# A change to a kernel

A Trainium2 kernel in raw Bass. Each change is traced through the code before it is run; then its result is given, and at the end why.

## The inputs

From the reference program:

~~~python
kernel_name = 'mk_decoder_postln_d1_seqx_r4_81af96'
~~~

The reference program's inputs, by name, type and shape:

~~~text
x: float32 [4, 512, 512]
ctx_2048: float32 [4, 512, 512]
L0_attn_W_K: float32 [16, 128, 512]
L0_attn_W_Q: float32 [16, 128, 512]
L0_attn_W_V: float32 [16, 128, 512]
L0_attn_W_O: float32 [512, 2048]
L0_xattn_gamma: float32 []
L0_ffn_W_g: float32 [2048, 512]
L0_ffn_W_u: float32 [2048, 512]
L0_ffn_W_d: float32 [512, 2048]
~~~

## The kernel

This version passes the check below. Parts that the changes do not touch are left out, as marked.

~~~python
import math
from contextlib import ExitStack
import numpy as np
import concourse.bass as bass
from concourse import mybir
F32 = mybir.dt.float32
F32R = mybir.dt.float32r
BF16 = mybir.dt.bfloat16
ALU = mybir.AluOpType
ACT = mybir.ActivationFunctionType
AX = mybir.AxisListType
P = 128
B, S, D = 4, 512, 512
H, DH = 16, 128
XH, XD = 8, 64
HID = 2048
NT = S // P
NC = D // P
NHT = HID // P
SPLIT = ((0, 0), (0, 1), (1, 0))
# ... lines 21 to 25 left out
class Norm:
    def __init__(self, ctx, nc, name):
        sb = lambda n, shape: ctx.enter_context(nc.sbuf_tensor(f"{name}_{n}", shape, F32))
# ... lines 29 to 32 left out
        sem = lambda n: ctx.enter_context(nc.semaphore(f"{name}_{n}"))
# ... lines 34 to 38 left out
def wait_apart(eng, k, sem, value):
    if not isinstance(value, int):
        if eng.engine not in k.wait_value:
            k.wait_value[eng.engine] = eng.alloc_register("wait_value")
        eng.reg_mov(k.wait_value[eng.engine], value)
        value = k.wait_value[eng.engine]
    eng.wait_ge(k.ready, 1)
    eng.wait_ge(sem, value)
def start_at_one(nc, k, *sems):
    for sem in sems:
        nc.vector.memset(k.unused[:, k.started:k.started + 1], 0.0).then_inc(sem, 1)
        k.started += 1
# ... lines 51 to 54 left out
        last = nc.vector.bn_stats(norm.stats[:, t, :], x)
# ... lines 56 to 58 left out
        last = nc.vector.bn_aggr(norm.mv[:, t, :], norm.stats[:, t, :])
# ... lines 60 to 65 left out
        last = nc.vector.tensor_scalar(outs[t], x, norm.mv[:, t, 0:1], norm.rstd[:, t:t + 1],
                                       ALU.subtract, ALU.mult)
# ... lines 68 to 71 left out
def attention(nc, x_in, wk, wq, wv, wo, wg, wu, wd, acc, wT_ffn, k, norm):
# ... lines 73 to 100 left out
    NPAIR = P * NT * (NT + 1) // 2
    S_BANK = [(0, 0), (0, P), (1, 0), (2, 0)]
    PT_GROUPS = [(0,), (1,), (2, 3)]
    with ExitStack() as ctx:
        sb = lambda n, shape, dt=F32: ctx.enter_context(nc.sbuf_tensor(n, shape, dt))
        sem = lambda n: ctx.enter_context(nc.semaphore(n))
        xT = [sb(f"xT_{p}", [P, NC, B * S], F32R) for p in ("hi", "lo")]
        raw = {n: sb(f"raw_{n}", [P, D]) for n in ("wk", "wq", "wv", "wo")}
        wT = {n: [sb(f"{n}T_{p}", [P, D], F32R) for p in ("hi", "lo")] for n in raw}
        kT = [sb(f"kT_{p}", [P, S], F32R) for p in ("hi", "lo")]
        qT = [sb(f"qT_{p}", [P, S], F32R) for p in ("hi", "lo")]
        vT = sb("vT", [P, S])
        v = [sb(f"v_{p}", [P, S], F32R) for p in ("hi", "lo")]
        probs = sb("probs", [P, NPAIR])
        raw_ffn = sb("raw_ffn", [P, 2, D])
        sign_ffn = sb("sign_ffn", [P, 2, D], BF16)
        pT = [sb(f"pT_{p}", [P, NPAIR], F32R) for p in ("hi", "lo")]
        zT = [sb(f"zT_{p}", [P, S], F32R) for p in ("hi", "lo")]
        low = sb("neg_max", [P, 2, NT])
        total = sb("prob_sum", [P, 2, NT])
        recip = sb("prob_recip", [P, 2, NT])
        banks = [ctx.enter_context(nc.psum_tensor(f"attn_bank{i}", [P, 512], F32)) for i in range(8)]
        proj_bank, score_bank, o_bank, z_bank = banks[0:2], banks[2:5], banks[5:7], banks[7]
# ... lines 124 to 131 left out
        scores_full, logits_ready, exp_done = sem("scores_full"), sem("logits_ready"), sem("exp_done")
        recip_ready = sem("recip_ready")
        pt_full, pt_hi, pt_lo = sem("pt_full"), sem("pt_hi"), sem("pt_lo")
        z_full, z_hi, z_lo = sem("z_full"), sem("z_hi"), sem("z_lo")
# ... lines 136 to 143 left out
        def wait_bank(pe, h, b, name, last):
            i = ORDER[last].index((b, name)) - 2
            if i >= 0:
                pb, pn = ORDER[last][i]
                if pn in WHOLE:
                    pe.wait_ge(proj_hi, full_count(h, pb, pn, last))
                else:
                    pe.wait_ge(proj_lo, lo_count(h, pb, pn, last))
            else:
                pe.wait_ge(proj_lo, h * LO_HEAD + (LO_START + i + 1))
        dest = {"k": kT, "q": qT, "v": v, **wT}
        with nc.Block() as block:
            @block.sync
            def _(sp):
# ... lines 158 to 176 left out
                def next_ffn(h, last):
                    sp.wait_ge(signed, h * 2 + 1)
                    load_d(h)
                    if not last:
                        sp.wait_ge(signed, h * 2 + 2)
                        load_gu(h + 1)
                load_gu(0)
                with sp.Fori(0, H - 2) as h:
                    next_ffn(h, False)
                    sp.wait_ge(proj_full, full_count(h, 2, "wv", False))
                    for n, w in (("wk", wk), ("wq", wq), ("wv", wv)):
                        sp.dma_start(raw[n][:], w[bass.ds(h + 2, 1), :, :].rearrange("o h d -> (o h) d")).then_inc(qkv_loaded, 16)
                    sp.wait_ge(proj_full, full_count(h, B - 1, "wo", False))
                    sp.dma_start(raw["wo"][:].rearrange("p (c f) -> p c f", f=DH),
                                 wo_v[:, :, bass.ds((h + 2) * DH, DH)]).then_inc(wo_loaded, 16)
# ... lines 192 to 198 left out
            def _(pe):
# ... lines 200 to 216 left out
                def scores():
                    for t in range(NT):
                        bank, col = S_BANK[t]
# ... lines 220 to 222 left out
                        if t > 0:
                            last.then_inc(scores_full, 1)
# ... lines 225 to 253 left out
                def step(h, b, last):
                    more = not (last and b == B - 1)
                    nb = (b + 1) % B
# ... lines 257 to 263 left out
                    pe.wait_ge(exp_done, i * NT + NT)
                    for g, js in enumerate(PT_GROUPS):
                        for j in js:
                            for t in range(j, NT):
                                at = pt_at[j] - pt_at[js[0]] + (t - j) * P
                                lt = nc.tensor.transpose(score_bank[g][:, at:at + P],
                                                         probs[:, s_at[t] + j * P:s_at[t] + (j + 1) * P], k.ident[:])
                        lt.then_inc(pt_full, 1)
# ... lines 272 to 279 left out
                    if b < 2:
# ... lines 281 to 283 left out
                        bank = bank_of(b, name, last)[:].bitcast(BF16)
                        for m in range((2, 1)[b]):
                            for c in range(NC):
                                at = (m * NC + c) * P
                                lt = nc.tensor.transpose(bank[:, at:at + P], sign_ffn[:, m, c * P:(c + 1) * P], k.ident16[:])
                        lt.then_inc(proj_full, 1)
# ... lines 290 to 295 left out
                    for j in range(NT):
                        if j < len(PT_GROUPS):
                            pe.wait_ge(pt_lo, i * len(PT_GROUPS) + (j + 1))
# ... lines 299 to 303 left out
                    last_mm.then_inc(z_full, 1)
# ... lines 305 to 328 left out
            def _(act):
                def hi(out, bank, cols, done):
                    nc.scalar.copy(out, bank[:, 0:cols]).then_inc(done, 1)
                def exps(i, par):
                    for t in range(NT):
                        cols = slice(s_at[t], s_at[t] + (t + 1) * P)
                        act.wait_ge(logits_ready, i * NT + (t + 1))
                        nc.scalar.activation(probs[:, cols], probs[:, cols], ACT.Exp, bias=low[:, par, t:t + 1], scale=-1.0,
                                             accum_out=total[:, par, t:t + 1]).then_inc(exp_done, 1)
# ... lines 338 to 349 left out
                def step(h, b, last):
                    more = not (last and b == B - 1)
                    i = h * B + b
                    if b < 2:
                        act.wait_ge(ffn_loaded, h * 48 + (32, 48)[b])
                        if b == 1:
                            act.wait_ge(proj_full, full_count(h, 0, "ffn_gu", last))
                        n = (2, 1)[b]
                        nc.scalar.activation(sign_ffn[:, 0:n, :], raw_ffn[:, 0:n, :], ACT.Sign).then_inc(signed, 1)
                    if more:
                        group(h, b, "k", last)
                        group(h, b, "q", last)
                    for g, js in enumerate(PT_GROUPS):
                        act.wait_ge(pt_full, i * len(PT_GROUPS) + (g + 1))
                        cols = sum(P * (NT - j) for j in js)
                        hi(pT[0][:, pt_at[js[0]]:pt_at[js[0]] + cols], score_bank[g], cols, pt_hi)
                    if more:
                        group(h, b, "vT", last)
                    if b == 2 and not last:
                        for name in ("wk", "wq", "wv"):
                            group(h, b, name, last)
                    if b == 0:
                        act.wait_ge(proj_full, full_count(h, b, "ffn_gu", last))
                        bank = bank_of(b, "ffn_gu", last)[:].bitcast(BF16).rearrange("p (m c f) -> p m c f", m=2, f=P)
                        nc.scalar.copy(gT[:, :, bass.ds(h * P, P)], bank[:, 0, :, :])
                        nc.scalar.copy(uT[:, :, bass.ds(h * P, P)], bank[:, 1, :, :]).then_inc(proj_hi, 1)
                    if b == 1:
                        act.wait_ge(proj_full, full_count(h, b, "ffn_d", last))
                        nc.scalar.copy(dT[:, bass.ds(h * D, D)], bank_of(b, "ffn_d", last)[:].bitcast(BF16)[:, 0:D]).then_inc(proj_hi, 1)
                    act.wait_ge(z_full, i + 1)
                    hi(zT[0][:], z_bank, S, z_hi)
                    if more:
                        exps(i + 1, (b + 1) % 2)
                        group(h, b, "v", last)
                    if b == B - 1 and not last:
                        group(h, b, "wo", last)
                with act.Fori(0, H - 1) as h:
                    for b in range(B):
                        step(h, b, False)
                for b in range(B):
                    step(H - 1, b, True)
            @block.vector
            def _(dve):
                def lo(parts, bank, at, cols, done):
                    nc.vector.tensor_tensor(parts[1][:, at:at + cols], bank[:, 0:cols], parts[0][:, at:at + cols].bitcast(F32),
                                            ALU.subtract).then_inc(done, 1)
                def rows_of_scores(i, par):
                    for t in range(NT):
                        bank, col = S_BANK[t]
                        wait_apart(dve, k, scores_full, i * 3 + (bank + 1))
                        n = (t + 1) * P
                        nc.vector.tensor_tensor_reduce(
                            out=probs[:, s_at[t]:s_at[t] + n], in0=score_bank[bank][:, col:col + n],
                            in1=k.mask[:, S - n:S], scale=-SCALE, scalar=3.0e38, op0=ALU.add, op1=ALU.min,
                            accum_out=low[:, par, t:t + 1]).then_inc(logits_ready, 1)
                start_at_one(nc, k, o_added)
                for t in range(B * NT):
                    dve.wait_ge(xt_hi, t + 1)
                    cols = slice(t * P, (t + 1) * P)
                    nc.vector.tensor_tensor(xT[1][:, :, cols], X_BANK[t % len(X_BANK)][:].rearrange("p (c n) -> p c n", n=P),
                                            xT[0][:, :, cols].bitcast(F32), ALU.subtract).then_inc(xt_lo, 1)
                for n, name in enumerate(START):
                    if name == "v":
                        rows_of_scores(0, 0)
                    if name != "vT":
                        dve.wait_ge(proj_hi, n + 1)
                        lo(dest[name], proj_bank[n % 2], 0, 512, proj_lo)
                def group(h, b, name, last):
                    dve.wait_ge(proj_hi, full_count(h, b, name, last))
                    lo(dest[name], bank_of(b, name, last), 0, 512, proj_lo)
                def step(h, b, last):
                    more = not (last and b == B - 1)
                    i = h * B + b
                    par = b % 2
                    if more:
                        group(h, b, "k", last)
                        group(h, b, "q", last)
                    dve.wait_ge(exp_done, i * NT + NT)
                    nc.vector.reciprocal(recip[:, par, :], total[:, par, :]).then_inc(recip_ready, 1)
                    for g, js in enumerate(PT_GROUPS):
                        dve.wait_ge(pt_hi, i * len(PT_GROUPS) + (g + 1))
                        lo(pT, score_bank[g], pt_at[js[0]], sum(P * (NT - j) for j in js), pt_lo)
                    if b == 2 and not last:
                        for name in ("wk", "wq", "wv"):
                            group(h, b, name, last)
                    dve.wait_ge(z_hi, i + 1)
                    lo(zT, z_bank, 0, S, z_lo)
                    if more:
                        rows_of_scores(i + 1, (b + 1) % 2)
                    dve.wait_ge(recip_ready, i + 1)
                    for t in range(NT):
                        dve.wait_ge(o_full, i * NT + (t + 1))
                        nc.vector.scalar_tensor_tensor(out=acc[:, b * NT + t, :], in0=O_BANK[t][:], scalar=recip[:, par, t:t + 1],
                                                       in1=acc[:, b * NT + t, :], op0=ALU.mult, op1=ALU.add).then_inc(o_added, 1)
                    if more:
                        group(h, b, "v", last)
                    if b == B - 1 and not last:
                        group(h, b, "wo", last)
                    if last:
                        dve.wait_ge(o_added, i * NT + (NT + 1))
                        tiles = [acc[:, b * NT + t, :] for t in range(NT)]
                        norm_stats(nc, dve, k, norm, tiles, LN_EPS, b, first=(b == 0))
                        norm_apply(nc, dve, norm, tiles, tiles, b)
                with dve.Fori(0, H - 1) as h:
                    for b in range(B):
                        step(h, b, False)
                for b in range(B):
# ... lines 457 to 482 stand in the diff
        x_hi, x_lo = sem("xn_hi"), sem("xn_lo")
        vt_full, vt_hi, vt_lo = sem("xvt_full"), sem("xvt_hi"), sem("xvt_lo")
        scores_full, max_ready, exp_done = sem("xscores_full"), sem("xmax_ready"), sem("xexp_done")
# ... lines 486 to 518 stand in the diff
                    nc.gpsimd.tensor_scalar(cp[par][0][:], twice[par][:], 1.0, 1.0, ALU.mult, ALU.mult).then_inc(cp_hi, 1)
# ... lines 520 to 707 stand in the diff
    with ExitStack() as ctx:
        sb = lambda n, shape, dt=F32: ctx.enter_context(nc.sbuf_tensor(n, shape, dt))
        sem = lambda n: ctx.enter_context(nc.semaphore(n))
        wdT = sb("wdT_f32r", [P, NHT * D], F32R)
        xhat = sb("xhat", [P, NT, D])
        scaled = sb("scaled", [P, NT, D])
        xq = sb("xq", [P, NT, D], BF16)
        xqT = sb("xqT", [P, NC, S], BF16)
        amax = sb("amax", [P, NT])
        steps = sb("levels_per_unit", [P, NT])
        step_next = sb("quant_step_next", [P, NT])
        step_now = sb("quant_step_now", [P, NT])
        spread = sb("spread_step", [P, NT, P])
        row_step = sb("row_step", [P, S])
        gate = [sb(f"gate{i}", [P, S]) for i in range(2)]
        silu = [sb(f"silu{i}", [P, S]) for i in range(2)]
        prod = [sb(f"prod{i}", [P, S]) for i in range(2)]
        pT = [[sb(f"prod{i}_{p}", [P, S], F32R) for p in ("hi", "lo")] for i in range(2)]
        g_bank = [ctx.enter_context(nc.psum_tensor(f"g_bank{i}", [P, 512], F32)) for i in range(2)]
        u_bank = [ctx.enter_context(nc.psum_tensor(f"u_bank{i}", [P, 512], F32)) for i in range(2)]
        y_bank = [ctx.enter_context(nc.psum_tensor(f"y_bank{i}", [P, 512], F32)) for i in range(4)]
        amax_ready, steps_a, steps_ready, scaled_ready, spread_ready = (
            sem("amax_ready"), sem("quant_recip"), sem("steps_ready"), sem("scaled_ready"), sem("spread_ready"))
        wd_ready = sem("wd_ready")
        xq_ready, step_kept = sem("xq_ready"), sem("step_kept")
        row_full, row_ready = sem("row_full"), sem("row_ready")
        xqt_full, xqt_ready = sem("xqt_full"), sem("xqt_ready")
        gu_full, gate_ready, silu_ready, prod_ready = sem("gu_full"), sem("gate_ready"), sem("silu_ready"), sem("prod_ready")
        p_hi, p_lo, down_done = sem("p_hi"), sem("p_lo"), sem("down_done")
        y_full, y_added, stored = sem("y_full"), sem("y_added"), sem("stored")
        N2_STATS, N2_APPLY, NQ_STATS, NQ_APPLY, STEPS, SCALED, QUANTISE, SPREAD = 3, 5, 6, 8, 9, 10, 11, 12
        N3_STATS, N3_APPLY = 0, 2
        X_BANKS = (g_bank[0], u_bank[0])
        def tiles_of(b):
            return [acc[:, bass.ds(b * NT + t, 1), :].rearrange("p o d -> p (o d)") for t in range(NT)]
        with nc.Block() as block:
            @block.sync
            def _(sp):
                with sp.Fori(0, B) as b:
                    sp.wait_ge(norm3.done, b + 1)
                    sp.dma_start(out_v[:, bass.ds(b * NT, NT), :], acc[:, bass.ds(b * NT, NT), :]).then_inc(stored, 16)
                sp.wait_ge(stored, 16 * B)
            @block.gpsimd
            def _(pool):
                def split_lo(b, t):
                    i = t % 2
                    pool.wait_ge(p_hi, b * NHT + (t + 1))
                    nc.gpsimd.tensor_tensor(pT[i][1][:], prod[i][:], pT[i][0][:].bitcast(F32), ALU.subtract).then_inc(p_lo, 1)
                norm_gpsimd(nc, pool, norm2, k.minus_half, 0)
                norm_gpsimd(nc, pool, norm_q, k.minus_half, 0)
                def batch(b, first, last):
                    for t in range(NHT):
                        if t == N3_STATS and not first:
                            norm_gpsimd(nc, pool, norm3, k.minus_half, b - 1)
                        split_lo(b, t)
                        if t == N2_STATS - 1 and not last:
                            norm_gpsimd(nc, pool, norm2, k.minus_half, b + 1)
                        if t == NQ_STATS - 1 and not last:
                            norm_gpsimd(nc, pool, norm_q, k.minus_half, b + 1)
                batch(0, True, False)
                with pool.Fori(1, B - 1) as b:
                    batch(b, False, False)
                batch(B - 1, False, True)
                norm_gpsimd(nc, pool, norm3, k.minus_half, B - 1)
            @block.tensor
            def _(pe):
                def turn_x(b, first):
# ... lines 775 to 777 left out
                    for c in range(NC):
                        bank = X_BANKS[c // 2][:].bitcast(BF16)
                        for t in range(NT):
                            at = c % 2 * S + t * P
                            last = nc.tensor.transpose(bank[:, at:at + P], xq[:, t, c * P:(c + 1) * P], k.ident16[:])
# ... lines 783 to 815 left out
                def batch(b, first, last):
                    pe.wait_ge(xqt_ready, b * 2 + 2)
                    pe.wait_ge(row_ready, b + 1)
                    gate_up(b, 0)
                    gate_up(b, 1)
                    for t in range(NHT):
                        if t + 2 < NHT:
                            gate_up(b, t + 2)
                        if t == NHT - 2 and not last:
                            turn_x(b + 1, False)
                        down(b, t, first)
                        if t == NHT - 2 and not last:
                            spread_steps(b + 1)
# ... lines 829 to 833 left out
            def _(act):
                def keep_xqT(b):
                    for c in range(2):
                        act.wait_ge(xqt_full, b * 2 + (c + 1))
                        nc.scalar.copy(xqT[:, 2 * c:2 * c + 2, :],
                                       X_BANKS[c][:].bitcast(BF16).rearrange("p (c n) -> p c n", n=S)).then_inc(xqt_ready, 1)
                def keep_steps(b):
                    act.wait_ge(row_full, b + 1)
                    nc.scalar.copy(row_step[:], g_bank[0][:]).then_inc(row_ready, 1)
                for t in range(NHT):
                    nc.scalar.copy(wdT[:, t * D:(t + 1) * D], dT[:, t * D:(t + 1) * D]).then_inc(wd_ready, 1)
                keep_xqT(0)
                keep_steps(0)
                def hi(b, t):
# ... lines 848 to 851 left out
                    nc.scalar.copy(pT[i][0][:], prod[i][:]).then_inc(p_hi, 1)
                def batch(b, last):
                    for t in range(NHT):
                        i = t % 2
                        act.wait_ge(gate_ready, b * NHT + (t + 1))
                        nc.scalar.activation(silu[i][:], gate[i][:], ACT.Silu).then_inc(silu_ready, 1)
                        if t >= 1:
                            hi(b, t - 1)
                    if not last:
                        keep_xqT(b + 1)
                    hi(b, NHT - 1)
                    if not last:
                        keep_steps(b + 1)
# ... lines 865 to 868 left out
            def _(dve):
# ... lines 870 to 880 left out
                def quant_steps(b, first):
# ... lines 882 to 884 left out
                    nc.vector.tensor_reduce(amax[:], xhat[:], AX.X, ALU.max, apply_absolute_value=True).then_inc(amax_ready, 1)
                    dve.wait_ge(amax_ready, b + 1)
                    nc.vector.tensor_scalar(step_next[:], amax[:], 1.0 / 127.0, None, ALU.mult)
                    nc.vector.reciprocal(steps[:], amax[:]).then_inc(steps_a, 1)
                    dve.wait_ge(steps_a, b + 1)
                    nc.vector.tensor_scalar(steps[:], steps[:], 127.0, None, ALU.mult).then_inc(steps_ready, 1)
# ... lines 891 to 924 left out
                def product(b, t):
# ... lines 926 to 929 left out
                    nc.vector.tensor_tensor(prod[i][:], u_bank[i][:], silu[i][:], ALU.mult).then_inc(prod_ready, 1)
                def batch(b, first, last):
# ... lines 932 to 936 left out
                    for t in range(NHT):
                        i = t % 2
                        dve.wait_ge(gu_full, b * NHT + (t + 1))
                        nc.vector.tensor_tensor(gate[i][:], g_bank[i][:], row_step[:], ALU.mult).then_inc(gate_ready, 1)
# ... lines 941 to 967 left out
                    for t in range(NT):
                        dve.wait_ge(y_full, b * NT + (t + 1))
                        nc.vector.scalar_tensor_tensor(out=tiles[t], in0=y_bank[t][:], scalar=step_now[:, t:t + 1],
                                                       in1=tiles[t], op0=ALU.mult, op1=ALU.add).then_inc(y_added, 1)
# ... lines 972 to 977 left out
class Constants:
    def __init__(self, ctx, nc):
        sb = lambda n, shape, dt=F32: ctx.enter_context(nc.sbuf_tensor(n, shape, dt))
        self.ident = sb("ident", [P, P])
# ... lines 982 to 1004 left out
def decoder_layer(nc, x, context, wk, wq, wv, wo, gamma, wg, wu, wd, out):
    with ExitStack() as ctx:
        acc = ctx.enter_context(nc.sbuf_tensor("acc", [P, B * NT, D], F32))
# ... lines 1008 to 1033 left out
~~~

## The check

Each version is built for the chip and then run in the instruction-level simulator with its race detector on. The run must end, and the outputs must be finite and agree with the reference within bounds. A version can fail by a data race, a semaphore race, a deadlock, NaN or inf, wrong values, a read of memory that it has not written, or a refusal by the build. The simulator fills memory that was never written with NaN and refuses most reads of bytes that still belong to an earlier tile.

## Change 1, to the kernel above

~~~diff
--- before.py
+++ after.py
@@ -457,26 +457,29 @@
                     step(H - 1, b, True)
                 dve.wait_ge(norm.done, B)
 def cross_attention(nc, ctx_in, gamma_in, acc, k):
+    S_AHEAD, PT_AHEAD = 10, 2
     ctx_v = ctx_in.rearrange("b (t p) d -> p (b t) d", p=P)
     XSCALE = 1.0 / math.sqrt(XD)
+    ITEMS, UNITS = B * XH, B * XH * NT
+    PAIRS = XH // 2
     with ExitStack() as ctx:
         sb = lambda n, shape, dt=F32: ctx.enter_context(nc.sbuf_tensor(n, shape, dt))
         sem = lambda n: ctx.enter_context(nc.semaphore(n))
         gamma = sb("gamma", [P, 1])
-        nat = sb("ctx_rows", [P, NT, D])
+        nat = sb("ctx_rows", [P, PAIRS, D])
         twice = [sb(f"ctx_twice{i}", [P, D]) for i in range(2)]
-        val = [sb(f"val_{p}", [P, NT, NT, 4, XD], F32R) for p in ("hi", "lo")]
+        val = [sb(f"val_{p}", [P, NT, PAIRS, 4, XD], F32R) for p in ("hi", "lo")]
         xs = [sb(f"xs{i}", [P, D], F32R) for i in range(2)]
         cp = [[sb(f"cp{i}_{p}", [P, D], F32R) for p in ("hi", "lo")] for i in range(2)]
-        probs = [sb(f"xprobs{i}", [P, NT, S]) for i in range(2)]
+        probs = [sb(f"xprobs{i}", [P, NT, S]) for i in range(4)]
         pT = [sb(f"xpT_{p}", [P, NT, S], F32R) for p in ("hi", "lo")]
-        negmax = sb("xneg_max", [P, 2, NT])
-        total = sb("xprob_sum", [P, 2, NT])
-        recip = sb("xprob_recip", [P, 2, NT])
-        banks = [ctx.enter_context(nc.psum_tensor(f"x_bank{i}", [P, 512], F32)) for i in range(7)]
-        pt_bank, score_bank, z_bank = banks[0:4], banks[4:6], banks[6]
+        negmax = sb("xneg_max", [P, 4, NT])
+        total = sb("xprob_sum", [P, 4, NT])
+        recip = sb("xprob_recip", [P, 4, NT])
+        banks = [ctx.enter_context(nc.psum_tensor(f"x_bank{i}", [P, 512], F32)) for i in range(8)]
+        pt_bank, score_bank, z_bank = banks[0:4], banks[4:6], banks[6:8]
         gamma_loaded = sem("gamma_loaded")
-        nat_loaded = sem("ctx_loaded")
+        nat_loaded = [sem(f"ctx_loaded{p}") for p in range(PAIRS)]
         twice_loaded = [sem(f"ctx_twice_loaded{i}") for i in range(2)]
         zeroed = sem("x_zeroed")
         cp_hi, cp_ready = sem("cp_hi"), sem("cp_ready")
@@ -486,33 +489,67 @@
         recip_ready, probs_ready = sem("xrecip_ready"), sem("xprobs_ready")
         pt_full, pt_hi, pt_lo = sem("xpt_full"), sem("xpt_hi"), sem("xpt_lo")
         z_full, z_added = sem("xz_full"), sem("xz_added")
+        def ahead(b, h, d):
+            return b + (h + d) // XH, (h + d) % XH
+        def exists(n, limit):
+            return not isinstance(n, int) or 0 <= n < limit
+        def wait_count(eng, sem, value):
+            if not isinstance(value, int) or value > 0:
+                eng.wait_ge(sem, value)
+        def values_follow(b, h):
+            return h % 2 == 1 and exists(b + 1, B)
+        def s_slot(u):
+            return u + u // (2 * NT)
+        def v_slot(pair):
+            return s_slot(2 * NT * pair + 2 * NT - 1) + 1
+        assert s_slot(XH * NT) % 2 == 0
+        def batches(eng, step):
+            for h in range(XH):
+                step(-1, h)
+            with eng.Fori(0, B - 1) as b:
+                for h in range(XH):
+                    step(b, h)
+            for h in range(XH):
+                step(B - 1, h)
         with nc.Block() as block:
             @block.sync
             def _(sp):
-                sp.dma_start(gamma[:], gamma_in[None, :].to_broadcast([P, 1])).then_inc(gamma_loaded, 16)
                 def load_twice(b, h):
                     for half in range(2):
                         sp.dma_start(twice[h % 2][half * XD:(half + 1) * XD, :],
                                      ctx_in[bass.ds(b, 1), h * XD:(h + 1) * XD, :].rearrange("o r d -> (o r) d")).then_inc(twice_loaded[h % 2], 16)
+                def load_values(b, pair):
+                    sp.dma_start(nat[:, pair, :], ctx_v[:, bass.ds(b * NT + pair, 1), :].rearrange("p o d -> p (o d)")).then_inc(nat_loaded[pair], 16)
                 load_twice(0, 0)
-                sp.dma_start(nat[:], ctx_v[:, 0:NT, :]).then_inc(nat_loaded, 16)
+                for pair in range(2):
+                    load_values(0, pair)
                 load_twice(0, 1)
-                def batch(b, last):
+                for pair in range(2, PAIRS):
+                    load_values(0, pair)
+                sp.dma_start(gamma[:], gamma_in[None, :].to_broadcast([P, 1])).then_inc(gamma_loaded, 16)
+                for pair in range(PAIRS):
+                    sp.wait_ge(vt_full, pair + 1)
+                    load_values(1, pair)
+                def step(b, h):
+                    m = b * XH + h
+                    nb, nh = ahead(b, h, 6)
+                    if exists(m + 6, ITEMS) and exists(m + 4, ITEMS):
+                        wait_count(sp, cp_ready, m + 5)
+                        load_twice(nb, nh)
+                    if h % 2 == 1 and not isinstance(b, int):
+                        sp.wait_ge(vt_full, (b + 1) * PAIRS + (h // 2 + 1))
+                        load_values(b + 2, h // 2)
+                for h in range(XH):
+                    step(-1, h)
+                with sp.Fori(0, B - 2) as b:
                     for h in range(XH):
-                        if not (last and h + 2 >= XH):
-                            sp.wait_ge(cp_ready, b * XH + (h + 1))
-                            load_twice(b if h + 2 < XH else b + 1, (h + 2) % XH)
-                        if h == 0 and not last:
-                            sp.wait_ge(vt_full, b * NT + NT)
-                            sp.dma_start(nat[:], ctx_v[:, bass.ds((b + 1) * NT, NT), :]).then_inc(nat_loaded, 16)
-                with sp.Fori(0, B - 1) as b:
-                    batch(b, False)
-                batch(B - 1, True)
+                        step(b, h)
+                for h in range(XH):
+                    step(B - 2, h)
+                for h in range(XH):
+                    step(B - 1, h)
             @block.gpsimd
             def _(pool):
-                for p in range(2):
-                    last = nc.gpsimd.memset(val[p][:].bitcast(F32), 0.0)
-                last.then_inc(zeroed, 1)
                 def split_context(b, h):
                     par = h % 2
                     wait_apart(pool, k, twice_loaded[par], b * (16 * XH) + 32 * (h // 2 + 1))
@@ -520,188 +557,176 @@
                     pool.wait_ge(cp_hi, b * XH + (h + 1))
                     nc.gpsimd.tensor_tensor(cp[par][1][:], twice[par][:], cp[par][0][:].bitcast(F32),
                                             ALU.subtract).then_inc(cp_ready, 1)
-                def normalise(m, par):
-                    wait_apart(pool, k, recip_ready, m + 1)
-                    for t in range(NT):
-                        nc.gpsimd.tensor_scalar(probs[par][:, t, :], probs[par][:, t, :], recip[:, par, t:t + 1], 1.0,
-                                                ALU.mult, ALU.mult).then_inc(probs_ready, 1)
-                split_context(0, 0)
-                split_context(0, 1)
-                normalise(0, 0)
-                pool.wait_ge(scores_full, NT)
-                split_context(0, 2)
-                def step(b, h, last):
+                def step(b, h):
                     m = b * XH + h
-                    if not (last and h == XH - 1):
-                        normalise(m + 1, (h + 1) % 2)
-                    if not (last and h + 3 >= XH):
-                        wait_apart(pool, k, scores_full, m * NT + 2 * NT)
-                        split_context(b if h + 3 < XH else b + 1, (h + 3) % XH)
-                with pool.Fori(0, B - 1) as b:
-                    for h in range(XH):
-                        step(b, h, False)
-                for h in range(XH):
-                    step(B - 1, h, True)
+                    if exists(m + 4, ITEMS):
+                        if exists(m + 2, ITEMS):
+                            wait_apart(pool, k, scores_full, m * NT + 3 * NT)
+                        split_context(*ahead(b, h, 4))
+                    if exists(m + 2, ITEMS):
+                        wait_apart(pool, k, recip_ready, m + 3)
+                        q = (h + 2) % 4
+                        for t in range(NT):
+                            nc.gpsimd.tensor_scalar(probs[q][:, t, :], probs[q][:, t, :], recip[:, q, t:t + 1], 1.0,
+                                                    ALU.mult, ALU.mult).then_inc(probs_ready, 1)
+                batches(pool, step)
             @block.tensor
             def _(pe):
-                def transpose_values(b):
-                    pe.wait_ge(nat_loaded, b * 16 + 16)
+                def transpose_values(b, h, u):
+                    pair = h // 2
+                    bank = score_bank[v_slot(pair) % 2]
+                    pe.wait_ge(nat_loaded[pair], b * 16 + 32)
+                    wait_count(pe, exp_done, u + S_AHEAD)
                     for j in range(NT):
-                        for t in range(NT):
-                            last = nc.tensor.transpose(pt_bank[j][:, t * P:(t + 1) * P], nat[:, t, j * P:(j + 1) * P], k.ident[:])
-                        last.then_inc(vt_full, 1)
-                def scores_tile(m, h, t):
+                        last = nc.tensor.transpose(bank[:, j * P:(j + 1) * P], nat[:, pair, j * P:(j + 1) * P], k.ident[:])
+                    last.then_inc(vt_full, 1)
+                def scores_tile(b, h, j, v):
+                    u = h * NT + j
+                    wait_bank(b, u, v)
+                    nb, nh = ahead(b, h, (j + S_AHEAD) // NT)
+                    t = (j + S_AHEAD) % NT
+                    if t == 0:
+                        pe.wait_ge(cp_ready, nb * XH + (nh + 1))
+                        pe.wait_ge(x_lo, nb * XH + (nh + 1))
                     for p in range(2):
-                        last = nc.tensor.matmul(score_bank[t % 2][:], xs[h % 2][:, t * P:(t + 1) * P], cp[h % 2][p][:],
+                        last = nc.tensor.matmul(score_bank[s_slot(u) % 2][:], xs[nh % 2][:, t * P:(t + 1) * P], cp[nh % 2][p][:],
                                                 start=(p == 0), stop=(p == 1))
                     last.then_inc(scores_full, 1)
-                pe.wait_ge(zeroed, 1)
-                transpose_values(0)
-                for h in range(2):
-                    pe.wait_ge(x_lo, h + 1)
-                    pe.wait_ge(cp_ready, h + 1)
-                    for t in range(NT):
-                        if h * NT + t >= 2:
-                            pe.wait_ge(exp_done, h * NT + t - 1)
-                        scores_tile(h, h, t)
-                def step(b, h, last):
+                def wait_bank(b, u, v):
+                    if isinstance(v, int) and v < 2:
+                        pe.wait_ge(vt_lo, v + 1)
+                    elif u % (2 * NT) == 0:
+                        pe.wait_ge(exp_done, v)
+                    elif u % (2 * NT) == 1:
+                        if b == B - 1 and u > 1:
+                            pe.wait_ge(exp_done, v - 2)
+                        else:
+                            pe.wait_ge(vt_lo, (b + 1) * PAIRS + u // (2 * NT))
+                    else:
+                        pe.wait_ge(exp_done, v - 1)
+                def step(b, h):
                     m = b * XH + h
                     par, pair = h % 2, h // 2
-                    if h == 0:
-                        pe.wait_ge(vt_lo, b * NT + NT)
-                    pe.wait_ge(probs_ready, m * NT + NT)
                     for j in range(NT):
-                        for t in range(NT):
-                            lt = nc.tensor.transpose(pt_bank[j][:, t * P:(t + 1) * P], probs[par][:, t, j * P:(j + 1) * P], k.ident[:])
-                        lt.then_inc(pt_full, 1)
-                    more = not (last and h + 2 >= XH)
-                    if more:
-                        pe.wait_ge(cp_ready, m + 3)
-                        pe.wait_ge(x_lo, m + 3)
-                    for j in range(NT):
-                        if more:
-                            pe.wait_ge(exp_done, m * NT + (NT + j + 3))
-                            scores_tile(m + 2, h + 2, j)
-                        if j == 0 and par == 0:
-                            pe.wait_ge(z_added, b * (XH // 2) + (pair + 1))
-                        pe.wait_ge(pt_lo, m * NT + (j + 1))
-                        for n, (vp, pp) in enumerate(SPLIT):
-                            lt = nc.tensor.matmul(z_bank[:], val[vp][:, j, pair, 2 * par:2 * par + 2, :].rearrange("p a d -> p (a d)"),
-                                                  pT[pp][:, j, :], start=(par == 0 and j == 0 and n == 0),
-                                                  stop=(par == 1 and j == NT - 1 and n == 2))
-                    if par == 1:
-                        lt.then_inc(z_full, 1)
-                    if h == XH - 1 and not last:
-                        transpose_values(b + 1)
+                        u = m * NT + j
+                        if exists(u + PT_AHEAD, UNITS):
+                            nh = ahead(b, h, (j + PT_AHEAD) // NT)[1]
+                            jt = (j + PT_AHEAD) % NT
+                            if jt == 0:
+                                pe.wait_ge(probs_ready, u + PT_AHEAD + NT)
+                            wait_count(pe, pt_lo, u + PT_AHEAD - NT + 1)
+                            for t in range(NT):
+                                lt = nc.tensor.transpose(pt_bank[jt][:, t * P:(t + 1) * P],
+                                                         probs[nh % 4][:, t, jt * P:(jt + 1) * P], k.ident[:])
+                            lt.then_inc(pt_full, 1)
+                        if exists(u + S_AHEAD, UNITS):
+                            scores_tile(b, h, j, u + S_AHEAD)
+                        if exists(u, UNITS):
+                            if j == 0 and par == 0:
+                                pe.wait_ge(z_added, b * PAIRS + (pair + 1))
+                                pe.wait_ge(vt_lo, b * PAIRS + (pair + 1))
+                            pe.wait_ge(pt_lo, u + 1)
+                            for n, (vp, pp) in enumerate(SPLIT):
+                                lt = nc.tensor.matmul(z_bank[pair % 2][:], val[vp][:, j, pair, 2 * par:2 * par + 2, :].rearrange("p a d -> p (a d)"),
+                                                      pT[pp][:, j, :], start=(par == 0 and j == 0 and n == 0),
+                                                      stop=(par == 1 and j == NT - 1 and n == 2))
+                            if par == 1 and j == NT - 1:
+                                lt.then_inc(z_full, 1)
+                        if j == NT - 1 and values_follow(b, h):
+                            transpose_values(b, h, u)
+                for h in range(XH):
+                    step(-1, h)
+                pe.wait_ge(zeroed, 1)
                 with pe.Fori(0, B - 1) as b:
                     for h in range(XH):
-                        step(b, h, False)
+                        step(b, h)
                 for h in range(XH):
-                    step(B - 1, h, True)
-            def quarters(x, j):
-                return x[:, j, :, 0:4:3, :]
+                    step(B - 1, h)
+            def values_of(x, pair):
+                return x[:, :, pair, 0:4:3, :]
+            def transposed(pair):
+                return score_bank[v_slot(pair) % 2][:].rearrange("p (a c d) -> p a c d", a=NT, c=2)
             @block.scalar
             def _(act):
-                def values_hi(b):
+                def step(b, h):
+                    m = b * XH + h
                     for j in range(NT):
-                        act.wait_ge(vt_full, b * NT + (j + 1))
-                        nc.scalar.copy(quarters(val[0], j), pt_bank[j][:].rearrange("p (a c d) -> p a c d", a=NT, c=2)).then_inc(vt_hi, 1)
-                def x_split_hi(b, h):
-                    rows = slice(h % 2 * XD, (h % 2 + 1) * XD)
-                    nc.scalar.activation(xs[h % 2][rows, :], acc[rows, bass.ds(b * NT + h // 2, 1), :].rearrange("p o d -> p (o d)"),
-                                         ACT.Copy, scale=XSCALE).then_inc(x_hi, 1)
-                def exp_tile(m, par, t):
-                    act.wait_ge(max_ready, m * NT + (t + 1))
-                    nc.scalar.activation(probs[par][:, t, :], score_bank[t % 2][:], ACT.Exp, bias=negmax[:, par, t:t + 1],
-                                         accum_out=total[:, par, t:t + 1]).then_inc(exp_done, 1)
-                x_split_hi(0, 0)
-                x_split_hi(0, 1)
-                act.wait_ge(zeroed, 1)
-                values_hi(0)
-                for h in range(2):
-                    for t in range(NT):
-                        exp_tile(h, h, t)
-                    if h == 0:
-                        x_split_hi(0, 2)
-                def step(b, h, last):
-                    m = b * XH + h
-                    par = h % 2
-                    more = not (last and h + 2 >= XH)
-                    for j in range(NT):
-                        act.wait_ge(pt_full, m * NT + (j + 1))
-                        nc.scalar.copy(pT[0][:, j, :], pt_bank[j][:]).then_inc(pt_hi, 1)
-                        if j >= 1 and more:
-                            exp_tile(m + 2, par, j - 1)
-                    if more:
-                        exp_tile(m + 2, par, NT - 1)
-                    if not (last and h + 3 >= XH):
-                        act.wait_ge(scores_full, m * NT + 2 * NT)
-                        x_split_hi(b if h + 3 < XH else b + 1, (h + 3) % XH)
-                    if h == XH - 1 and not last:
-                        values_hi(b + 1)
-                with act.Fori(0, B - 1) as b:
-                    for h in range(XH):
-                        step(b, h, False)
-                for h in range(XH):
-                    step(B - 1, h, True)
+                        u = m * NT + j
+                        if exists(u + S_AHEAD - 1, UNITS):
+                            v = u + S_AHEAD - 1
+                            q = (h + (j + S_AHEAD - 1) // NT) % 4
+                            t = (j + S_AHEAD - 1) % NT
+                            slot = s_slot((h * NT + j - 1) % (XH * NT))
+                            act.wait_ge(max_ready, v + 1)
+                            nc.scalar.activation(probs[q][:, t, :], score_bank[slot % 2][:], ACT.Exp, bias=negmax[:, q, t:t + 1],
+                                                 accum_out=total[:, q, t:t + 1]).then_inc(exp_done, 1)
+                        if exists(u + PT_AHEAD, UNITS):
+                            jt = (j + PT_AHEAD) % NT
+                            act.wait_ge(pt_full, u + PT_AHEAD + 1)
+                            nc.scalar.copy(pT[0][:, jt, :], pt_bank[jt][:]).then_inc(pt_hi, 1)
+                        if j == 2 and exists(m + 4, ITEMS):
+                            nb, nh = ahead(b, h, 4)
+                            rows = slice(nh % 2 * XD, (nh % 2 + 1) * XD)
+                            if exists(m + 2, ITEMS):
+                                act.wait_ge(scores_full, m * NT + 3 * NT)
+                            nc.scalar.activation(xs[nh % 2][rows, :], acc[rows, bass.ds(nb * NT + nh // 2, 1), :].rearrange("p o d -> p (o d)"),
+                                                 ACT.Copy, scale=XSCALE).then_inc(x_hi, 1)
+                    if values_follow(b, h):
+                        pair = h // 2
+                        act.wait_ge(vt_full, (b + 1) * PAIRS + (pair + 1))
+                        nc.scalar.copy(values_of(val[0], pair), transposed(pair)).then_inc(vt_hi, 1)
+                batches(act, step)
             @block.vector
             def _(dve):
-                def values_lo(b):
-                    for j in range(NT):
-                        dve.wait_ge(vt_hi, b * NT + (j + 1))
-                        nc.vector.tensor_tensor(quarters(val[1], j), pt_bank[j][:].rearrange("p (a c d) -> p a c d", a=NT, c=2),
-                                                quarters(val[0], j).bitcast(F32), ALU.subtract).then_inc(vt_lo, 1)
-                def x_split_lo(b, h):
-                    rows = slice(h % 2 * XD, (h % 2 + 1) * XD)
-                    other = slice((1 - h % 2) * XD, (2 - h % 2) * XD)
-                    dve.wait_ge(x_hi, b * XH + (h + 1))
-                    nc.vector.scalar_tensor_tensor(out=xs[h % 2][other, :], in0=acc[rows, bass.ds(b * NT + h // 2, 1), :].rearrange("p o d -> p (o d)"),
-                                                   scalar=XSCALE, in1=xs[h % 2][rows, :].bitcast(F32),
-                                                   op0=ALU.mult, op1=ALU.subtract).then_inc(x_lo, 1)
-                def max_tile(m, par, t):
-                    dve.wait_ge(scores_full, m * NT + (t + 1))
-                    nc.vector.tensor_reduce(negmax[:, par, t:t + 1], score_bank[t % 2][:], AX.X, ALU.max, negate=True).then_inc(max_ready, 1)
-                def reciprocals(m, par):
-                    dve.wait_ge(exp_done, m * NT + NT)
-                    nc.vector.reciprocal(recip[:, par, :], total[:, par, :]).then_inc(recip_ready, 1)
-                start_at_one(nc, k, z_added)
-                dve.wait_ge(gamma_loaded, 16)
-                x_split_lo(0, 0)
-                x_split_lo(0, 1)
-                dve.wait_ge(zeroed, 1)
-                values_lo(0)
-                for t in range(NT):
-                    max_tile(0, 0, t)
-                reciprocals(0, 0)
-                for t in range(NT):
-                    max_tile(1, 1, t)
-                x_split_lo(0, 2)
-                def step(b, h, last):
+                for p in range(2):
+                    last = nc.vector.memset(val[p][:, :, :, 1:3, :].bitcast(F32), 0.0)
+                last.then_inc(zeroed, 1)
+                start_at_one(nc, k, z_added, z_added)
+                def step(b, h):
                     m = b * XH + h
                     par, pair = h % 2, h // 2
-                    more = not (last and h + 2 >= XH)
-                    if not (last and h == XH - 1):
-                        reciprocals(m + 1, 1 - par)
                     for j in range(NT):
-                        dve.wait_ge(pt_hi, m * NT + (j + 1))
-                        nc.vector.tensor_tensor(pT[1][:, j, :], pt_bank[j][:], pT[0][:, j, :].bitcast(F32), ALU.subtract).then_inc(pt_lo, 1)
-                        if more:
-                            max_tile(m + 2, par, j)
-                    if not (last and h + 3 >= XH):
-                        x_split_lo(b if h + 3 < XH else b + 1, (h + 3) % XH)
-                    if par == 1:
-                        dve.wait_ge(z_full, b * (XH // 2) + (pair + 1))
+                        u = m * NT + j
+                        if j == NT - 1 and exists(m + 2, ITEMS):
+                            q = (h + 2) % 4
+                            dve.wait_ge(exp_done, m * NT + 3 * NT)
+                            nc.vector.reciprocal(recip[:, q, :], total[:, q, :]).then_inc(recip_ready, 1)
+                        if exists(u + S_AHEAD, UNITS):
+                            q = (h + (j + S_AHEAD) // NT) % 4
+                            t = (j + S_AHEAD) % NT
+                            dve.wait_ge(scores_full, u + S_AHEAD + 1)
+                            nc.vector.tensor_reduce(negmax[:, q, t:t + 1], score_bank[s_slot(h * NT + j) % 2][:], AX.X, ALU.max,
+                                                    negate=True).then_inc(max_ready, 1)
+                        if exists(u + PT_AHEAD, UNITS):
+                            jt = (j + PT_AHEAD) % NT
+                            dve.wait_ge(pt_hi, u + PT_AHEAD + 1)
+                            nc.vector.tensor_tensor(pT[1][:, jt, :], pt_bank[jt][:], pT[0][:, jt, :].bitcast(F32), ALU.subtract).then_inc(pt_lo, 1)
+                        if j == 2 and exists(m + 4, ITEMS):
+                            nb, nh = ahead(b, h, 4)
+                            rows = slice(nh % 2 * XD, (nh % 2 + 1) * XD)
+                            other = slice((1 - nh % 2) * XD, (2 - nh % 2) * XD)
+                            dve.wait_ge(x_hi, nb * XH + (nh + 1))
+                            nc.vector.scalar_tensor_tensor(out=xs[nh % 2][other, :], in0=acc[rows, bass.ds(nb * NT + nh // 2, 1), :].rearrange("p o d -> p (o d)"),
+                                                           scalar=XSCALE, in1=xs[nh % 2][rows, :].bitcast(F32),
+                                                           op0=ALU.mult, op1=ALU.subtract).then_inc(x_lo, 1)
+                    if par == 1 and exists(m, ITEMS):
+                        dve.wait_ge(z_full, b * PAIRS + (pair + 1))
                         tile = acc[:, bass.ds(b * NT + pair, 1), :].rearrange("p o d -> p (o d)")
-                        nc.vector.scalar_tensor_tensor(out=tile, in0=z_bank[:], scalar=gamma[:, 0:1], in1=tile,
+                        nc.vector.scalar_tensor_tensor(out=tile, in0=z_bank[pair % 2][:], scalar=gamma[:, 0:1], in1=tile,
                                                        op0=ALU.mult, op1=ALU.add).then_inc(z_added, 1)
-                    if h == XH - 1 and not last:
-                        values_lo(b + 1)
+                    if values_follow(b, h):
+                        dve.wait_ge(vt_hi, (b + 1) * PAIRS + (pair + 1))
+                        nc.vector.tensor_tensor(values_of(val[1], pair), transposed(pair), values_of(val[0], pair).bitcast(F32),
+                                                ALU.subtract).then_inc(vt_lo, 1)
+                for h in range(XH):
+                    step(-1, h)
+                dve.wait_ge(gamma_loaded, 16)
                 with dve.Fori(0, B - 1) as b:
                     for h in range(XH):
-                        step(b, h, False)
+                        step(b, h)
                 for h in range(XH):
-                    step(B - 1, h, True)
-                dve.wait_ge(z_added, B * XH // 2 + 1)
+                    step(B - 1, h)
+                dve.wait_ge(z_added, B * PAIRS + 2)
 def ffn(nc, acc, wT, out, k, norm2, norm_q, norm3):
     out_v = out.rearrange("b (t p) d -> p (b t) d", p=P)
     gT, uT, dT = wT
~~~

### Trace

1. Hunks in order.
- Buffers: `nat` becomes per-pair with semaphores `nat_loaded[pair]`; `probs`, `negmax`, `total`, `recip` go from 2 to 4 slots; PSUM goes from 7 to 8 banks, with `z_bank` now two.
- Helpers: `ahead`, `exists`, `wait_count`, `s_slot`, `v_slot`, and `batches`, which runs a prologue pass with b = -1.
- Sync queue: new order of `load_twice`, `load_values`, `gamma`.
- Pool: the split runs 4 items ahead, the normalise 2 ahead; the zeroing of `val` moves to the vector engine.
- PE: scores run 10 units ahead, transposes 2 ahead; value transposes share the score banks.
- ACT and DVE: both follow the same shifts; `z_added` starts at 2.

2. Score bank slots. `s_slot(u) = u + u // 8`, so pair 0 of a batch takes slots 0..7 and its values slot 8; `v_slot` is 9·pair + 8. `s_slot(32)` is 36, even, so parity repeats between batches. In the prologue the first score has u = -10: h = 5, j = 2, local index 22, slot 24, bank 0. Score 1 is slot 25, bank 1. Value pairs 0..3 take slots 8, 17, 26, 35, which are banks 0, 1, 0, 1.

3. Can a score overwrite values that are still being read? Scores 0 and 1 wait `vt_lo` 1 and 2, the readers of pairs 0 and 1. Score 2 (local 24, slot 27) waits `exp_done` 2, so score 1's exp is done. Score 3 (local 25, slot 28) waits `vt_lo` 3, which is pair 2 in slot 26. Score 4 waits `exp_done` 3, the exp of score 2. These match the slots two earlier.

4. Can values overwrite a score? `wait_count(pe, exp_done, u + S_AHEAD)`: pair 2 has u = -9, so it waits for 1, score 0 in bank 0. Pair 3 has u = -1, so it waits for 9, score 8 at local 30, slot 33, bank 1. In the last batch no values follow, and local 9 waits `exp_done` v - 2, which covers local 6 in slot 6, the same bank. ACT's `slot` uses local u - 1 modulo 32, the index under which PE wrote score u + 9. All consistent.

5. `b == B - 1` inside the Fori compares a loop value with an integer. The printed lines do not show what that comparison yields, so nothing rests on it.

6. Reuse of `probs`, `pT`, `z_bank`. The exp of item i's first tile follows score 4i, issued at u = 4i - 10, after transposes through 4i - 8; item i - 4 ended at 4i - 13. `pT` for unit u + 2 is written after `pt_full`, whose transposes are issued after the Z matmuls of u - 2; the Trainium skill's tensor engine page says matmuls start and complete in program order. `z_added` starting at 2 lets global pair q wait for q - 1 adds, that is, pair q - 2 in the same bank. Each closes. The width of `k.unused` for the second start column is left out.

7. The zeroing: the DVE memsets only the middle quarters `1:3`; `values_of` writes `0:4:3`, the other two. PE waits `zeroed` before the first Z matmul. Every byte of `val` has a writer.

8. Context loads on the sync queue, in program order:
- `load_twice(0, 0)`, values 0 and 1 of batch 0, `load_twice(0, 1)`, values 2 and 3, `gamma`;
- then `for pair in range(PAIRS): sp.wait_ge(vt_full, pair + 1)` with `load_values(1, pair)`;
- only then `step(-1, h)`, where m = -4 is the first that issues `load_twice` for item 2 (m + 6 = 2, waiting `cp_ready` 1).
So item 2's context is not issued until `vt_full` has reached 4. Question: can `vt_full` reach 4 without item 2?

9. PE in the prologue, counting `vt_full`:
- h = 1, j = 3: pair 0, `nat_loaded[0]` at -16 + 32 = 16, no exp wait: `vt_full` 1.
- h = 3: pair 1: `vt_full` 2.
- h = 5: j = 2 and j = 3 issue scores 0 and 1 of item 0, needing `cp_ready` 1 and `x_lo` 1. Then pair 2 waits `exp_done` 1: `vt_full` 3.
- h = 6: j = 0, 1 issue scores 2, 3; j = 2, 3 issue scores 4, 5 of item 1, needing `cp_ready` 2.
- h = 7: j = 0, 1 issue scores 6, 7. At j = 2, u = -2 and v = 8: `t = (2 + 10) % 4 = 0`, and `ahead(-1, 7, 3)` gives (0, 2). The line `pe.wait_ge(cp_ready, nb * XH + (nh + 1))` waits for 3.
- h = 7, j = 3: score 9, and only after it `transpose_values` for pair 3, the fourth `vt_full`.
The fourth increment therefore stands behind `cp_ready` 3 on the PE queue.

10. Who can raise `cp_ready` to 3? Only the third `split_context` on the pool. For (0, 2) it waits `twice_loaded[0]` at 32 · (2 // 2 + 1) = 64. `load_twice(0, 0)` gave 32. The other 32 come only from `load_twice(0, 2)` in the sync step m = -4, behind the wait on `vt_full` 4. No other line increments `twice_loaded[0]`.

11. Could an earlier wait release it? The sync waits on `vt_full` 1, 2, 3 pass, since items 0 and 1 have their context (`twice_loaded[0]` and `[1]` at 32 each). The pool's split of item 2 at m = -2 also waits `scores_full` 4, which PE reaches at h = 6. That much progresses. Then the cycle stands: sync waits `vt_full` 4; PE waits `cp_ready` 3; pool waits `twice_loaded[0]` 64; that increment lies behind sync's wait. All four waits are unconditional in the printed prologue, with Python integers, so no schedule avoids them.

12. The remaining counts of the steady loop agree: sync's Fori loads batch b + 2 after `vt_full` (b + 1) · 4 + pair + 1, and the pool's normalise of item m + 1 needs exps that ACT issues at j = 2 of step m - 1. They are not reached.

13. Weighing: no race turned up in the bank, slot or buffer reuse. The sync order, with batch 1's values placed ahead of item 2's `load_twice`, closes a cycle over sync, PE and pool in the prologue of cross attention, before any Z product. The forecast is a deadlock, certain on every schedule.

Verdict before the run: it deadlocks (chance of passing: 3 in 100).

### Result

The version was refused by the build.

~~~text
ValueError: Cannot take boolean of RuntimeValue at compile time! Try & or | instead
  line 642, in _: step(b, h)
  line 623, in step: scores_tile(b, h, j, u + S_AHEAD)
  line 585, in scores_tile: wait_bank(b, u, v)
  line 601, in wait_bank: if b == B - 1 and u > 1:
~~~

## Trying a fix

The message says that `if b == B - 1 and u > 1` in `wait_bank` asks for the boolean of a RuntimeValue. `step(b, h)` under `pe.Fori(0, B - 1)` passes its runtime `b` through `scores_tile`; local `u` 0 takes the branch above, and `u` 1 is the first to evaluate the comparison. Change 1 added that line. The loop covers batches 0 to B - 2 only, so a runtime `b` must take the `vt_lo` branch, and an `isinstance` test supplies that. No other printed helper compares a runtime value: `exists` and `wait_count` test the type first. Steps 8 to 11 also hold: sync waits for `vt_full` 4 before `load_twice(0, 2)`, which PE needs for `cp_ready` 3 before the fourth value transpose. Batch 1's value loads must follow sync's prologue steps.

~~~diff
--- before.py
+++ after.py
@@ -528,7 +528,4 @@
                     load_values(0, pair)
                 sp.dma_start(gamma[:], gamma_in[None, :].to_broadcast([P, 1])).then_inc(gamma_loaded, 16)
-                for pair in range(PAIRS):
-                    sp.wait_ge(vt_full, pair + 1)
-                    load_values(1, pair)
                 def step(b, h):
                     m = b * XH + h
@@ -542,4 +539,7 @@
                 for h in range(XH):
                     step(-1, h)
+                for pair in range(PAIRS):
+                    sp.wait_ge(vt_full, pair + 1)
+                    load_values(1, pair)
                 with sp.Fori(0, B - 2) as b:
                     for h in range(XH):
@@ -599,5 +599,5 @@
                         pe.wait_ge(exp_done, v)
                     elif u % (2 * NT) == 1:
-                        if b == B - 1 and u > 1:
+                        if isinstance(b, int) and b == B - 1 and u > 1:
                             pe.wait_ge(exp_done, v - 2)
                         else:
~~~

The type test keeps runtime batches on the `vt_lo` wait and leaves the last batch unchanged. Sync's prologue now waits only for `cp_ready` 1 to 4, none of which needs batch 1's values; PE first needs those at the end of `step(0, 1)`. Counts per semaphore stay the same. Remaining risks are the left-out width of `k.unused`, the SBUF total with four `probs` buffers, and a race that the refused build hid. A pass is likelier than not. Chance of passing: 80 in 100.

The patched version stopped with an error in the simulator.

~~~text
ValueError: sem-ge-reg wait on semaphore #170 (xpt_lo) compares with register PE_tmp_2855 = -1, which the hardware reads as unsigned 4294967295. A wait value must be between 0 and 2147483647.
~~~

### A second try, on top of the first

The first try's faults are gone: the build passed, and PE has left its prologue. Another fault, which the refused build hid, now shows. The message names `xpt_lo`, that is `pt_lo`, and a PE register holding -1. In `step(b, h)` at runtime b = 0, h = 0, j = 0, u is 0, so `wait_count(pe, pt_lo, u + PT_AHEAD - NT + 1)` gives 0 + 2 - 4 + 1 = -1. `wait_count` drops non-positive values only for Python integers. Change 1 added both lines. A repair needs a count that is never negative in the loop and still covers unit u - 2, the last user of the bank. Count u does: it is 0 at first, and PE already waited for it before the Z matmuls of u - 1. Every other printed runtime wait value is non-negative.

~~~diff
--- before.py
+++ after.py
@@ -615,5 +615,5 @@
                             if jt == 0:
                                 pe.wait_ge(probs_ready, u + PT_AHEAD + NT)
-                            wait_count(pe, pt_lo, u + PT_AHEAD - NT + 1)
+                            wait_count(pe, pt_lo, u)
                             for t in range(NT):
                                 lt = nc.tensor.transpose(pt_bank[jt][:, t * P:(t + 1) * P],
~~~

The needed count is u - 1, so waiting for u is one stronger. It cannot block, because the preceding unit's `pe.wait_ge(pt_lo, u + 1)` asked for the same number. In the prologue u is negative and the wait drops out; at u = 0 the register holds 0, which is allowed. The bank's last reader stays covered. What remains is a semaphore or data race later in the steady loop or last batch, not yet reached by the simulator. Chance of passing: 85 in 100.

The patched version passed the check.

The last run confirms that the patched version passes in the simulator; it was not run on a chip. It cures the refused build and the count of -1. `wait_count(pe, pt_lo, u)` adds no wait in effect, and the line could also be dropped. The first try's "must follow sync's prologue steps" is too strong: following `load_twice(0, 2)` is enough. Its move gives up the early issue of those loads, and no run tested it alone.

## Why change 1 failed

A comparison on a RuntimeValue, such as the `Fori` index here, has no Python truth value; the first message gives the rule. Before the change, the Python flag `last` decided such cases, as in `more = not (last and h + 2 >= XH)`. The second message gives another rule: a register wait value may not be negative. The old loop waits were protected because each added a positive offset to its item or batch count. The build's refusal hid this second fault.

On a chip. The build refuses this version, so no program exists and nothing reaches a chip.

The trace in hindsight. Step 5 went wrong. It named `b == B - 1` inside the `Fori`, said the printed lines do not show what it yields, and dropped it. The printed code gave a strong hint: `exists`, `wait_count` and the first test of `wait_bank` all put `isinstance(..., int)` before comparing such a value, and this line does not. In `more = not (last and b == B - 1)` of `attention`, `b` is a Python `range` index.

Step 12 went wrong too: it let the remaining counts of the steady loop agree, without working out the `pt_lo` count at the first unit of the loop.

Step 13 ranked a deadlock first, although a refusal while the program is being built comes before any wait runs.

The cycle of steps 8 to 11 holds on a recount. Two details there are off. At h = 7, j = 2 the tensor queue reaches `pe.wait_ge(probs_ready, u + PT_AHEAD + NT)`, a wait for 4, before `cp_ready` 3, so it would stop there first; the pool normalises item 0 only after its blocked split of item 2, so the cycle closes just the same. Step 11 also speaks of four waits but lists three. That deadlock was never run. The patched version does not have this cycle: sync's `step(-1, h)` calls load item 2 at h = 4, before the waits for `vt_full` 1 to 4.

To carry over. When a helper is shared between integer prologue calls and a `Fori` body, check that every `if` and `and` on the loop index is preceded by an `isinstance` test or decided by a Python flag such as `last`, and work out every wait value at the first loop trip, since a guard that drops non-positive integers does not drop a register's value.
